# A change to a kernel

A Trainium2 kernel in raw Bass. Each change is traced through the code before it is run; then its result is given, and at the end why.

## The inputs

From the reference program:

~~~python
kernel_name = 'mk_adj_ffn_d2_adj_r2_a0d0bd'
~~~

The reference program's inputs, by name, type and shape:

~~~text
x: float32 [5000, 128]
adj: float32 [5000, 5000]
L0_gnn_h0: float32 [5000, 128]
L0_gnn_y: float32 [5000, 16]
L0_ffn_Wr: float32 [128, 8]
L0_ffn_W1s: float32 [128, 512]
L0_ffn_b1s: float32 [512]
L0_ffn_W2s: float32 [512, 128]
L0_ffn_b2s: float32 [128]
L0_ffn_W1p: float32 [8, 128, 512]
L0_ffn_b1p: float32 [8, 512]
L0_ffn_W2p: float32 [8, 512, 128]
L0_ffn_b2p: float32 [8, 128]
L1_gnn_weight: float32 [257, 128]
L1_gnn_bias: float32 [128]
L1_ffn_gate_w: float32 [128, 8]
L1_ffn_gate_b: float32 [8]
L1_ffn_W1: float32 [8, 128, 256]
L1_ffn_b1: float32 [8, 256]
L1_ffn_W2: float32 [8, 256, 128]
L1_ffn_b2: float32 [8, 128]
~~~

## The kernel

This version passes the check below. Parts that the changes do not touch are left out, as marked.

~~~python
from contextlib import ExitStack
import numpy as np
import concourse.bass as bass
from concourse import mybir
ALU = mybir.AluOpType
ACT = mybir.ActivationFunctionType
F32 = mybir.dt.float32
F32R = mybir.dt.float32r
BF16 = mybir.dt.bfloat16
U32 = mybir.dt.uint32
AX = mybir.AxisListType
N = 5000
P = 128
D = 128
CW = 512
CH = -(-N // CW)
NB = CH * CW // P
TB = CW // P
CLS = 16
E = 8
# ... lines 21 to 32 left out
A_STEPS = {"aggregate": 0, "residual": 9, "stats": 10, "var": 11, "power": 12, "norm": 13, "turn": 16,
           "copy": 17, "router": 19, "logits": 20, "exp": (21, 22, 23, 24), "top": (26, 27, 28),
           "turn_mask": 30, "copy_mask": 31, "write_mask": 32, "spread": 2, "high": 38, "low": 40}
TILE = CW
REGION = (CH + 1) * CW
# ... lines 38 to 47 stand in the diff
A_FIRST = {"top": (33, 35, 37), "turn_mask": 39, "copy_mask": 41, "write_mask": 41, "exp": (22, 23, 24, 25)}
Z_FIRST = {}
Z_LAST = {}
class Layer:
    def __init__(self, name, shared, per_expert, down_lag, steps, first, last):
# ... lines 53 to 59 left out
        self.steps, self.first, self.last = steps, {**steps, **first}, {**steps, **last}
# ... lines 61 to 68 left out
        same = [x for x in range(e) if self.down_bank(x) == self.down_bank(e)]
        if same:
            return chunk * self.experts + same[-1] + 1
        same = [x for x in range(self.experts) if self.down_bank(x) == self.down_bank(e)]
        return (chunk - 1) * self.experts + same[-1] + 1
def kernel_body(nc, x_t, adj_in, adj_out, h0_t, y_t, wr0, w1s, b1_0, w2s, b2_0,
                                  w1p, w2p, wg, wg_bias, gate_w, gate_b, w1_1, b1_1, w2_1, b2_1, out):
    ctx = ExitStack()
    place = {}
    def sb(name, shape, dt=F32):
        t = ctx.enter_context(nc.sbuf_tensor(name, shape, dt))
        place[name] = nc.sbuf_base - int(np.prod(shape[1:])) * mybir.dt.size(dt)
        return t
    def over(name, shape, old):
        return nc.alloc_sbuf_tensor_at(name, shape, F32R, offset=place[old])
    def psum(name):
        return ctx.enter_context(nc.psum_tensor(name, [P, CW], F32))
    def sem(name):
        return ctx.enter_context(nc.semaphore(name))
    LA, LZ = Layer("a", 1, 4, 2, A_STEPS, A_FIRST, {}), Layer("b", 0, 2, 4, Z_STEPS, Z_FIRST, Z_LAST)
    xres = sb("xres", [P, NB, D])
# ... lines 90 to 99 left out
    ring = sb("ring", [P, 5, LB * CW])
# ... lines 101 to 108 left out
    absum = sb("absum", [P, CW])
    aggf = sb("aggf", [P, CW])
    xnc = sb("xnc", [P, TB, D])
# ... lines 112 to 146 left out
    red2 = sb("red2", [P, TB])
    maskt = sb("maskt", [E, CW])
    WZ = LZ.hidden * P
# ... lines 150 to 153 left out
    def xnl(b):
        return xnl_chunk(b // TB)[:, b % TB * D:(b % TB + 1) * D]
    adj_over_w2 = over("adj_over_w2", [P, 2, 4, CW], "w2")
    adj_over_m = nc.alloc_sbuf_tensor_at("adj_over_m", [P, 2, CW], F32R, offset=place["m"] + 2 * CW * 4)
    def adj_part(low, b):
# ... lines 159 to 168 stand in the diff
    def late_sb(name, shape, dt=F32, home="mabs"):
        t = nc.alloc_sbuf_tensor_at(name, shape, dt, offset=place[home] + spare[home])
        spare[home] += -(-int(np.prod(shape[1:])) * mybir.dt.size(dt) // 32) * 32
        assert spare[home] <= {"mabs": 2 * CW * 4, "absum": CW * 4}[home]
        return t
    upper = late_sb("upper", [P, P], BF16)
    every = late_sb("every", [P, P], BF16)
    oh = late_sb("oh", [P, TB, E], BF16)
    e1 = late_sb("e1", [P, TB])
    e2 = late_sb("e2", [P, TB])
    pos = late_sb("pos", [P, TB, E])
# ... lines 180 to 186 stand in the diff
    over_limit = late_sb("over_limit", [P, E, CH])
    ntile = late_sb("ntile", [P, E])
    cum = late_sb("cum", [P, E])
    shift = late_sb("shift", [P, E])
    passed = late_sb("passed", [P, TILES, E])
    shifted = late_sb("shifted", [P, TILES, E])
    tile_e = late_sb("tile_e", [P, TILES], F32, "absum")
# ... lines 194 to 200 stand in the diff
    dbank = [psum("d0"), psum("d1")]
    misc = psum("misc")
# ... lines 203 to 209 stand in the diff
    x_landed = [sem(f"x_landed{i}") for i in range(4)]
    weights_landed = sem("weights_landed")
    up_landed = sem("up_landed")
# ... lines 213 to 225 left out
    xn_last_landed = sem("xn_last_landed")
    xn_high = sem("xn_high")
    xn_low, xn_low_odd = sem("xn_low"), sem("xn_low_odd")
# ... lines 229 to 235 stand in the diff
    table_chain = sem("table_chain")
    table_made = sem("table_made")
    xt_landed = [sem(f"xt_landed{i}") for i in range(XT_BUFS)]
    wb_landed = [sem(f"wb_landed{i}") for i in range(WB_BUFS)]
# ... lines 240 to 246 stand in the diff
    aux_landed = sem("aux_landed")
    weights2_landed = sem("weights2_landed")
    graph_weights_landed = sem("graph_weights_landed")
# ... lines 250 to 275 left out
    def wait(eng, s, value):
        if isinstance(value, int) and value <= 0:
            return
        eng.wait_ge(s, value)
# ... lines 280 to 283 left out
    def blks(chunk):
        return bass.ds(chunk * TB, TB)
    def pipeline(eng, iteration, to=CH + 3):
# ... lines 287 to 304 left out
    def add_abs(eng, k, b):
        wait(eng, abs_made, k * NB + b + 1)
        wait(eng, abs_added, k * (NB - 1) + b - 1)
        eng.tensor_tensor(absum[:], mabs[:, b % 2, :], absum[:], ALU.add).then_inc(abs_added, 1)
# ... lines 309 to 323 left out
        return 16 * (DEFER * LOADS // 4 + (k - DEFER) * (LOADS // 2) + l // 2 + 1)
    def y_in(j, c):
        at = (2 * j + c) * CW
# ... lines 327 to 336 stand in the diff
        return part.bitcast(F32) if what == "down" else part
    def tile_bias(t, what, hb=0):
        at = 6 * D + {"up": hb, "down": 2}[what]
        return wb[:, t % WB_BUFS, at:at + 1].bitcast(F32)
    def up_weights(e):
        raw = ffn[:] if e < LA.shared else maskb[:, e - LA.shared, :]
        return raw, slice(e * LA.per_expert * P, (e + 1) * LA.per_expert * P)
# ... lines 344 to 348 left out
    def _(sp):
        def load_x(i):
            sp.dma_start(xres[:, i * 10:(i + 1) * 10, :], x_t[:, i * 10:(i + 1) * 10, :]).then_inc(x_landed[i], 16)
# ... lines 352 to 435 left out
        sp.dma_start(wgs, wg[0:2 * D, :].rearrange("(g d) o -> d g o", g=2)).then_inc(graph_weights_landed, 16)
        sp.dma_start(wedge, wg[2 * D:2 * D + 1, :].to_broadcast([P, D])).then_inc(graph_weights_landed, 16)
        sp.dma_start(wbias, wg_bias.to_broadcast([P, D])).then_inc(graph_weights_landed, 16)
# ... lines 439 to 441 left out
                         ).then_inc(ring2_landed[l % 5], 16)
        for l in range(5, LOADS):
            z_load(0, l)
# ... lines 445 to 451 stand in the diff
            row = sp.value_load(base_u[0:1, e:e + 1], min_val=0, max_val=(e + 1) * REGION - 2 * TILE)
            sp.dma_start(rows_dram[bass.ds(row, 2 * TILE), :].rearrange("(p q) d -> p q d", p=P), null_rows[:]
                         ).then_inc(rows_filled, 16)
        sp.dma_start(rows_dram[NULL_TILE:, :].rearrange("(p q) d -> p q d", p=P), null_rows[:, 0:TILE // P, :]
                     ).then_inc(rows_filled, 16)
        sp.wait_ge(table_made, 1)
# ... lines 458 to 466 stand in the diff
            e = sp.value_load(table[0:1, 1, t:t + 1], min_val=0, max_val=E - 1)
# ... lines 468 to 479 stand in the diff
            for t in range(TB):
                last = pe.transpose(misc[:, t * P:(t + 1) * P], src(t), ident[:])
            last.then_inc(done, 1)
# ... lines 483 to 490 left out
        def down(L, S, j, hb):
            e, part = divmod(hb, L.per_expert)
            d, at, first, last = dbank[L.down_bank(e)], slice(hb * D, (hb + 1) * D), part == 0, part == L.per_expert - 1
# ... lines 494 to 496 left out
            pe.matmul(d[:], w2[:, hb, :], h[:, hb % H_BUFS, :], start=first, stop=last).then_inc(S["down_made"], 1)
# ... lines 498 to 502 left out
        def turn_mask(L, S, j):
            wait(pe, S["mask_made"], j + 1)
            for t in range(TB):
                last = pe.transpose(misc[0:E, t * P:(t + 1) * P], mask[:, t, :], ident[:])
# ... lines 507 to 513 stand in the diff
            flat = oh[:].rearrange("p t e -> p (t e)")
            pe.matmul(misc[:, 0:TB * E], upper[:], flat, start=True, stop=False, skip_group_check=True)
            for d in range(1, TB):
                pe.matmul(misc[:, d * E:TB * E], every[:], flat[:, 0:(TB - d) * E], start=False, stop=False,
                          skip_group_check=True)
            for t in range(TB):
                last = pe.matmul(misc[:, TB * E:(TB + 1) * E], every[:], oh[:, t, :], start=False, stop=t == TB - 1,
                                 skip_group_check=True)
            last.then_inc(rank_made, 1)
        def router(L, S, j, which):
            wait(pe, S["xnf_made"], j + 1)
            for t in range(TB):
                last = pe.matmul(misc[:, t * E:(t + 1) * E], xnf[:, t * P:(t + 1) * P], wr[:, which, :],
                                 start=True, stop=True)
            last.then_inc(S["router_made"], 1)
# ... lines 529 to 535 left out
        def a_iteration(k, agg, mid, run_ffn, end):
            L, S = LA, SA
            for s in range(STEPS):
# ... lines 539 to 546 left out
                if run_ffn:
                    if isinstance(k, int) and k == 2 and s == 0:
                        pe.wait_ge(up_split, LA.experts)
# ... lines 550 to 567 left out
                if mid and s == 1:
# ... lines 569 to 571 left out
                    for t in range(TB):
                        last = pe.matmul(misc[:, t:t + 1], absum[:, t * P:(t + 1) * P], ones[:],
                                         start=True, stop=True)
                    last.then_inc(rowsum_made, 1)
# ... lines 576 to 591 left out
        def z_iteration(k, agg, mid):
            L, S = LZ, SZ
            for s in range(STEPS):
# ... lines 595 to 615 left out
                if mid and s == L.at("product", k):
# ... lines 617 to 621 left out
                    for t in range(TB):
                        pe.matmul(misc[:, t * P:(t + 1) * P], auxf[:, t * P:(t + 1) * P], wgs[:, 0, :],
                                  start=True, stop=False)
                        last = pe.matmul(misc[:, t * P:(t + 1) * P], aggf[:, t * P:(t + 1) * P], wgs[:, 1, :],
                                         start=False, stop=True)
                    last.then_inc(S["agg_turned"], 1)
# ... lines 628 to 634 left out
        def turn_in(t):
            pe.wait_ge(xt_landed[t % XT_BUFS], 16 * (t // XT_BUFS + 1))
            wait(pe, tile_low, t)
            for q in range(TB):
                last = pe.transpose(sbank[0][:, q * P:(q + 1) * P], tile_rows(t)[:, q, :], ident[:])
            last.then_inc(tile_turned, 1)
        def turn_out(t):
            pe.wait_ge(yt_made, t + 1)
            wait(pe, yo_made, t)
            for q in range(TB):
                last = pe.transpose(sbank[1][:, q * P:(q + 1) * P], (ffn, term)[t % 2][:, q * P:(q + 1) * P], ident[:])
            last.then_inc(yt_turned, 1)
        def tile_up_part(t, hb):
            n, u = t * LZ.per_expert + hb, ubank[hb % 2]
            pe.wait_ge(tile_low, t + 1)
            if hb == 0:
                pe.wait_ge(wb_landed[t % WB_BUFS], 16 * (t // WB_BUFS + 1))
# ... lines 652 to 655 left out
        def tile_down_part(t, hb):
# ... lines 657 to 660 left out
            pe.matmul(dbank[t % 2][:], tile_part(t, "down", hb), h[:, n % H_BUFS, :], start=hb == 0,
                      stop=hb == LZ.per_expert - 1).then_inc(tile_down, 1)
# ... lines 663 to 675 left out
    def _(act):
# ... lines 677 to 681 left out
        def y_high_copy(c):
            act.wait_ge(yraw_landed[min(c, 2)], 16 * 4)
            raw, at = y_piece(c)
            act.copy(ysta[:, at], raw).then_inc(y_high, 1)
        def iteration(L, S, k, agg, mid, run_ffn, bias):
            j = k - 1
            for s in range(STEPS):
                if L is LA and isinstance(k, int) and k == 0 and s % Y_BLOCKS == 0 and s // Y_BLOCKS + 1 < Y_PIECES:
                    y_high_copy(s // Y_BLOCKS + 1)
                if L is LA and isinstance(k, int) and k == 1 and 20 <= s < 20 + LA.experts:
                    act.wait_ge(up_landed, 32)
                    raw, at = up_weights(s - 20)
                    act.copy(w1h[:, at], raw).then_inc(up_high, 1)
                    if s == 20:
                        act.wait_ge(small_landed, 16 * 7)
                if L is LZ and agg and s < NB:
                    if isinstance(k, int) and k == 0 and s % TB == 0:
                        c = s // TB
                        act.wait_ge(xn_last_landed if c == CH - 1 else xn_landed, 16)
                        act.copy(xnh[:, c * TB:(c + 1) * TB, :], xn[:, c * TB:(c + 1) * TB, :]).then_inc(xn_high, 1)
# ... lines 702 to 707 left out
                if L is LZ and isinstance(k, int) and k == 0 and s == 5:
                    act.wait_ge(SA["experts_added"], CH * LA.experts)
# ... lines 710 to 713 left out
                if L is LZ and isinstance(k, int) and k == 1 and s == 3:
                    act.wait_ge(up_landed, 48)
                    act.copy(w1h[:, 0:WZ], stage[:, 0:WZ]).then_inc(up_high, 1)
                if L is LZ and isinstance(k, int) and k == 2 and s == 3:
                    act.wait_ge(dispatch_set, 1)
                    act.copy(biases[:, :, 0:2], b1z[:].rearrange("p (e f) -> p e f", e=E))
                    act.copy(biases[:, :, 2:4], b2z[:].unsqueeze(2).to_broadcast([P, E, 2])).then_inc(biases_joined, 1)
                    act.wait_ge(biases_joined, 1)
                    act.wait_ge(up_split, LA.experts + 1)
# ... lines 723 to 728 left out
                if mid and s == L.at("aggregate", k):
                    wait(act, S["agg_blocks"], k * NB)
                    wait(act, S["agg_turned"], j)
                    act.copy(aggf[:], abank[:]).then_inc(S["aggf_made"], 1)
# ... lines 733 to 747 left out
                if mid and L is LA and s == L.at("copy_mask", k):
                    wait(act, S["mask_turned"], j + 1)
                    wait(act, S["mask_written"], 16 * j)
                    act.copy(maskt[:], misc[0:E, :]).then_inc(S["maskt_made"], 1)
                if mid and L is LA and s == L.at("write_mask", k):
                    wait(act, S["maskt_made"], j + 1)
                    act.dma_start(mask_dram[bass.ds(j, 1)].rearrange("o e n -> (o e) n"), maskt[:]
                                  ).then_inc(S["mask_written"], 16)
                if mid and L is LZ and s == L.at("copy_aux", k):
                    wait(act, aux_turned, j + 1)
                    wait(act, S["agg_turned"], j)
                    wait(act, abs_made, CH * NB)
                    act.copy(auxf, misc[:]).then_inc(auxf_made, 1)
                if mid and s == L.at("copy", k):
# ... lines 762 to 770 stand in the diff
                        wait(act, S["up_made"], (k - 1) * L.hidden)
                    act.copy(xnfh[:], xnf[:]).then_inc(S["xnf_high"], 1)
        def spread_mask(L, S, j):
            wait(act, S["mask_written"], 16 * (j + 1))
            wait(act, S["experts_added"], L.experts * j)
            act.wait_ge(up_split, LA.experts)
            act.dma_start(maskb[:].rearrange("p e n -> p (e n)"),
                          mask_dram[bass.ds(j, 1)].rearrange("o e n -> o (e n)")
                          .to_broadcast([P, E * CW])).then_inc(S["maskb_landed"], 16)
        y_high_copy(0)
        pipeline(act, lambda k, agg, mid, run_ffn, end: iteration(LA, SA, k, agg, mid, run_ffn, b1), CH + 2)
        act.wait_ge(SA["down_made"], CH * LA.hidden)
        act.wait_ge(s_made, CH * NB)
        z_pipeline(act, lambda k, agg, mid: iteration(LZ, SZ, k, agg, mid, False, b1z))
        def tile_high_part(t):
            act.wait_ge(tile_turned, t + 1)
            wait(act, tile_up, t * LZ.per_expert)
            act.copy(xnfh[:], sbank[0][:]).then_inc(tile_high, 1)
# ... lines 789 to 794 left out
                act.activation(h[:, n % H_BUFS, :], ubank[hb % 2][:], ACT.Gelu, bias=tile_bias(t, "up", hb)
                               ).then_inc(tile_gelu, 1)
            if t + 1 < TILES:
                tile_high_part(t + 1)
        for j in range(CH):
            act.wait_ge(out_made, j + 1)
            act.dma_start(out[:, j * TB:(j + 1) * TB, :], xres[:, j * TB:(j + 1) * TB, :]).then_inc(out_written, 16)
        act.wait_ge(out_written, 16 * CH)
    @block.vector
    def _(dve):
        def norm_stats(stat_at, src, chain):
            carry(dve, dve_carried)
            for t in range(TB):
                last = dve.bn_stats(stats[:, stat_at + t, :], src(t))
            last.then_inc(chain, 1)
        def norm_var(stat_at, chain, base, var_ready):
            dve.wait_ge(chain, base + 1)
            carry(dve, dve_carried)
            for t in range(TB):
                last = dve.bn_aggr(mv[:, stat_at + t, :], stats[:, stat_at + t, :])
            last.then_inc(chain, 1)
            dve.wait_ge(chain, base + 2)
            dve.tensor_scalar(vareps[:, stat_at:stat_at + TB], mv[:, stat_at:stat_at + TB, 1], LN_EPS, None, ALU.add
                              ).then_inc(var_ready, 1)
        def norm_apply(stat_at, src, dst, rstd_ready, count, done):
            dve.wait_ge(rstd_ready, count)
            for t in range(TB):
                last = dve.tensor_scalar(dst[:, t, :], src(t), mv[:, stat_at + t, 0:1],
                                         rstd[:, stat_at + t:stat_at + t + 1], ALU.subtract, ALU.mult)
            last.then_inc(done, 1)
        def rows_of(j):
            return lambda t: xres[:, bass.ds(j * TB + t, 1), :].rearrange("p o d -> p (o d)")
# ... lines 827 to 830 left out
        def router_logits(S, j, biased):
# ... lines 832 to 834 left out
            if biased:
                dve.tensor_tensor(lg[:], v, gateb[:], ALU.add).then_inc(S["router_chain"], 1)
# ... lines 837 to 839 left out
            dve.tensor_reduce(red2[:], lg[:], AX.X, ALU.max).then_inc(S["router_chain"], 1)
            wait(dve, S["router_chain"], 2 * j + 2)
            dve.tensor_tensor(lg[:], lg[:], spread(red2), ALU.subtract).then_inc(S["lg_made"], 1)
# ... lines 843 to 845 left out
        def top_two(S, j, part, over_all):
            count = [(0, 6, 11)[part]]
            def step(ins):
                count[0] += 1
                ins.then_inc(S["mask_chain"], 1)
                dve.wait_ge(S["mask_chain"], TOP_STEPS * j + count[0])
# ... lines 852 to 857 left out
            if part == 0:
                wait(dve, S["exp_made"], TB * (j + 1))
                if over_all:
                    dve.wait_ge(dispatch_set, 1)
                wait(dve, posn_read if over_all else S["mask_turned"], j)
                one_hot(first, ex, e1 if over_all else red)
                step(dve.scalar_tensor_tensor(ex2[:], first[:], -2.0, ex[:], ALU.mult, ALU.add))
            elif part == 1:
                one_hot(second, ex2, e2 if over_all else red)
            elif over_all:
                dve.tensor_tensor(oh[:], first[:], second[:], ALU.add).then_inc(oh_made, 1)
# ... lines 869 to 876 stand in the diff
                step(dve.tensor_tensor(second[:], second[:], ex[:], ALU.mult))
                step(dve.tensor_reduce(red[:], second[:], AX.X, ALU.add))
                step(dve.reciprocal(red2[:], red[:]))
                assert count[0] == TOP_STEPS
                dve.tensor_tensor(mask[:], second[:], spread(red2), ALU.mult).then_inc(S["mask_made"], 1)
        def place_rows(j):
            def step(ins, at):
                ins.then_inc(place_chain, 1)
                dve.wait_ge(place_chain, 4 * j + at)
            wait(dve, rank_made, j + 1)
            step(dve.tensor_tensor(pos[:], misc[:, 0:TB * E].rearrange("p (t e) -> p t e", t=TB),
                                   base[:].unsqueeze(1).to_broadcast([P, TB, E]), ALU.add), 1)
            if not (isinstance(j, int) and j == CH - 1):
                dve.tensor_tensor(base_u[:], misc[:, TB * E:(TB + 1) * E], base[:], ALU.add).then_inc(base_counted, 1)
            dve.tensor_tensor(base[:], misc[:, TB * E:(TB + 1) * E], base[:], ALU.add).then_inc(posn_read, 1)
            step(dve.tensor_tensor(first[:], pos[:], first[:], ALU.mult), 2)
# ... lines 893 to 898 stand in the diff
            if s == L.at("logits", k):
                router_logits(S, j, biased)
            for part in range(3):
                if s == L.at("top", k)[part]:
                    top_two(S, j, part, biased)
            if L is LA and s == L.at("low", k):
                norm_low(S, j)
            if L is LZ and s == L.at("place", k):
                place_rows(j)
        def add_expert(L, S, j, e, bias):
# ... lines 909 to 912 left out
            if e < L.shared:
                dve.tensor_scalar(ffn[:], d[:], bias[:, e:e + 1], None, ALU.add).then_inc(S["experts_added"], 1)
# ... lines 915 to 926 left out
            dve.tensor_tensor(ffn[:], ffn[:], term[:], ALU.add).then_inc(S["experts_added"], 1)
        def input_stats(i, part):
            if part == 0:
                dve.wait_ge(x_landed[i], 16)
            for b in (i * 10 + 2 * part, i * 10 + 2 * part + 1):
                last = dve.bn_stats(stats0[:, b, :], xres[:, b, :])
            if part == 4:
                last.then_inc(setup_chain, 1)
        def input_var(i):
            piece = slice(i * 10, i * 10 + 10)
            dve.wait_ge(setup_chain, 3 * i + 1)
            for b in range(i * 10, i * 10 + 10):
                last = dve.bn_aggr(mv[:, b, :], stats0[:, b, :])
            last.then_inc(setup_chain, 1)
            dve.wait_ge(setup_chain, 3 * i + 2)
            dve.tensor_scalar(vareps[:, piece], mv[:, piece, 1], LN_EPS, None, ALU.add).then_inc(setup_chain, 1)
        def input_norm(i, part):
            dve.wait_ge(setup_rstd, i + 1)
            for b in (i * 10 + 2 * part, i * 10 + 2 * part + 1):
                last = dve.tensor_scalar(xn[:, b, :], xres[:, b, :], mv[:, b, 0:1], rstd[:, b:b + 1],
                                         ALU.subtract, ALU.mult)
            last.then_inc(xn_ready, 1)
# ... lines 949 to 957 left out
        def a_end(k, s):
            S, j = SA, k - 3
            if s == 5:
                wait(dve, S["ffn_turned"], j + 1)
                dve.tensor_tensor(xres[:, blks(j), :], xres[:, blks(j), :],
                                  misc[:].rearrange("p (t d) -> p t d", t=TB), ALU.add).then_inc(S["end_chain"], 1)
# ... lines 964 to 971 left out
        def a_iteration(k, agg, mid, run_ffn, end):
            L, S = LA, SA
            for s in range(STEPS):
# ... lines 975 to 991 left out
                if agg and s < NB:
# ... lines 993 to 998 left out
                    dve.tensor_tensor(m[:, s % M_BUFS, :], sbank[s % 2][:],
                                      ring[:, in_slot(k, l), (s % LB) * CW:(s % LB + 1) * CW], ALU.mult).then_inc(m_made, 1)
# ... lines 1001 to 1003 left out
                if edges and s % LB == 2 and s < NB:
# ... lines 1005 to 1008 left out
                    dve.tensor_tensor_reduce(late[:, i % 2, 0, :], late[:, i % 2, 0, :], late[:, i % 2, 1, :],
                                             1.0, 0.0, ALU.mult, ALU.add, xpart[:, i:i + 1]).then_inc(late_read, 1)
                if edges and 1 <= s <= NB:
# ... lines 1012 to 1019 left out
                    dve.tensor_tensor_reduce(junk[:, b % 2, :], ring[:, l % 2, piece], ring[:, 2 + l % 2, piece],
                                             1.0, 0.0, ALU.mult, ALU.add, rpart[:, b:b + 1]).then_inc(edges_read, 1)
                if edges and s == NB + 1:
                    wait(dve, edges_read, (k - DEFER + 1) * NB)
                    wait(dve, redge_chain, 3 * (k - DEFER) + 1)
                    dve.tensor_tensor(redge[:], redge[:], rpart[:], ALU.add).then_inc(redge_chain, 1)
                    wait(dve, late_read, (k - DEFER + 1) * XPER)
                    some = redge[:, bass.ds((k - DEFER) * XB, XB)]
                    for c in range(DEFER):
                        wait(dve, redge_chain, 3 * (k - DEFER) + 2 + c)
                        dve.tensor_tensor(some, some, xpart[:, c * XB:(c + 1) * XB], ALU.add).then_inc(redge_chain, 1)
                if mid and s == 2:
# ... lines 1032 to 1037 left out
                    dve.tensor_scalar(rinv[:], rinv[:], 1.0 - ALPHA, None, ALU.mult).then_inc(rl_chain, 1)
                if end:
                    a_end(k, s)
                if mid and s == L.at("residual", k):
# ... lines 1042 to 1048 left out
                    for t in range(TB):
                        row = xres[:, bass.ds(j * TB + t, 1), :].rearrange("p o d -> p (o d)")
                        last = dve.scalar_tensor_tensor(row, misc[:, t * P:(t + 1) * P], rinv[:, t:t + 1], row,
                                                        ALU.mult, ALU.add)
                    last.then_inc(S["mid_chain"], 1)
# ... lines 1054 to 1058 left out
                if mid and s == L.at("norm", k):
                    j = k - 1
                    wait(dve, S["xnc_turned"], j)
# ... lines 1062 to 1067 left out
        def z_iteration(k, agg, mid):
            L, S = LZ, SZ
            for s in range(STEPS):
# ... lines 1071 to 1081 left out
                if mid and s == L.at("bias", k):
                    xs = xres[:, blks(k - 1), :]
# ... lines 1084 to 1087 left out
                if mid and s == L.at("edge", k):
                    j = k - 1
                    wait(dve, S["mid_chain"], 5 * j + 1)
                    for t in range(TB):
                        row = xres[:, bass.ds(j * TB + t, 1), :].rearrange("p o d -> p (o d)")
                        last = dve.scalar_tensor_tensor(row, wedge, redge[:, bass.ds(j * TB + t, 1)], row,
                                                        ALU.mult, ALU.add)
                    last.then_inc(S["mid_chain"], 1)
                if mid and s == L.at("residual", k):
                    j = k - 1
                    xs = xres[:, blks(j), :]
                    wait(dve, S["mid_chain"], 5 * j + 2)
                    wait(dve, S["agg_turned"], j + 1)
                    dve.tensor_tensor(xs, xs, misc[:].rearrange("p (t d) -> p t d", t=TB), ALU.add
                                      ).then_inc(S["mid_chain"], 1)
                if mid and s == L.at("stats", k):
                    wait(dve, S["mid_chain"], 5 * (k - 1) + 3)
                    norm_stats(0, rows_of(k - 1), S["mid_chain"])
                if mid and s == L.at("var", k):
                    norm_var(0, S["mid_chain"], 5 * (k - 1) + 3, S["mid_var"])
                if mid and s == L.at("norm", k):
                    j = k - 1
# ... lines 1110 to 1116 stand in the diff
        def make_table():
            count = [0]
            def step(ins):
                count[0] += 1
                ins.then_inc(table_chain, 1)
                dve.wait_ge(table_chain, count[0])
            def over_tiles(r):
                return r.unsqueeze(1).to_broadcast([P, TILES, E])
            dve.wait_ge(posn_read, CH)
            step(dve.tensor_tensor(ntile[:], base[:], start[:], ALU.subtract))
            step(dve.tensor_tensor(over_limit[:], ntile[:].unsqueeze(2).to_broadcast([P, E, CH]), limit[:], ALU.is_gt))
            step(dve.tensor_reduce(ntile[:], over_limit[:], AX.X, ALU.add))
            step(dve.tensor_copy(cum[:], ntile[:]))
            for e in range(1, E):
                step(dve.tensor_tensor(cum[:, e:e + 1], cum[:, e - 1:e], ntile[:, e:e + 1], ALU.add))
            dve.tensor_scalar(shift[:], ntile[:], -float(TILE), float(REGION), ALU.mult, ALU.add)
            step(dve.tensor_tensor(passed[:], over_tiles(cum[:]), tiles[:].unsqueeze(2).to_broadcast([P, TILES, E]),
                                   ALU.is_le))
            dve.tensor_reduce(tile_e[:], passed[:], AX.X, ALU.add)
            step(dve.tensor_tensor(shifted[:], passed[:], over_tiles(shift[:]), ALU.mult))
            step(dve.tensor_reduce(tile_row[:], shifted[:], AX.X, ALU.add))
            step(dve.scalar_tensor_tensor(tile_row[:], tiles[:], float(TILE), tile_row[:], ALU.mult, ALU.add))
            dve.tensor_scalar(table[:, 0, :], tile_row[:], float(NULL_TILE), None, ALU.min)
            dve.tensor_scalar(table[:, 1, :], tile_e[:], float(E - 1), None, ALU.min).then_inc(table_made, 1)
        def tile_low_part(t):
# ... lines 1142 to 1152 stand in the diff
            if t + 1 < TILES:
                tile_low_part(t + 1)
            if t > 0:
                tile_out(t - 1)
            dve.wait_ge(tile_down, (t + 1) * LZ.per_expert)
            wait(dve, yt_turned, t - 1)
            dve.tensor_scalar((ffn, term)[t % 2][:], dbank[t % 2][:], tile_bias(t, "down"), None, ALU.add
# ... lines 1160 to 1170 stand in the diff
        pool.memset(euler[:], float(np.e))
        pool.memset(ones[:], 1.0)
        pool.iota(prio[:], [[0, TB], [-1, E]], base=E, channel_multiplier=0, allow_small_or_imprecise_dtypes=True)
        pool.memset(ident[:], 0.0).then_inc(ident_zeroed, 1)
        pool.wait_ge(ident_zeroed, 1)
        pool.affine_select(out=ident[:], in_=ident[:], compare_op=ALU.not_equal, fill=1.0, base=0,
                           pattern=[[-1, P]], channel_multiplier=1).then_inc(consts_set, 1)
# ... lines 1178 to 1185 left out
        def exponential(S, j, t):
            if t == 0:
                wait(pool, S["lg_made"], j + 1)
                wait(pool, S["mask_made"] if S is SA else oh_made, j)
            pool.tensor_tensor(ex[:, t, :], euler[:, t, :], lg[:, t, :], ALU.pow).then_inc(S["exp_made"], 1)
        def a_end(k, s):
            if s == 8:
                power(TB, SA["end_var"], SA["end_rstd"], k - 2)
            if s == 11:
                wait(pool, SA["xnext_made"], k - 2)
                carry(pool, pool_carried)
                pool.dma_start(xn_dram[:, blks(k - 3), :], xnext[:]).then_inc(SA["xnext_written"], 16)
        def a_iteration(k, agg, mid, run_ffn, end):
            for s in range(STEPS):
# ... lines 1200 to 1210 left out
                if agg and s == 12:
                    wait(pool, SA["mid_chain"], 4 * (k - 1) + 1)
                    carry(pool, pool_carried)
                    pool.dma_start(aux[:], h0_t[:, blks(k), :]).then_inc(h0_landed, 16)
        pipeline(pool, a_iteration, CH + 2)
        def dispatch_consts():
            pool.wait_ge(rowsum_made, CH)
            pool.memset(every[:], 1.0).then_inc(ones_set, 1)
            pool.wait_ge(ones_set, 1)
            pool.affine_select(out=upper[:], in_=every[:], compare_op=ALU.is_gt, fill=0.0, base=0,
                               pattern=[[1, P]], channel_multiplier=-1)
# ... lines 1222 to 1234 stand in the diff
                    a_end(CH + 2, s)
                    if s == 13:
                        pool.wait_ge(SA["xnext_written"], 16 * CH)
# ... lines 1238 to 1243 left out
                if isinstance(k, int) and k == 1 and s == 4:
                    pool.wait_ge(up_high, LA.experts + 1)
                    pool.wait_ge(up_landed, 48)
                    split_low(pool, w1l[:, 0:WZ], stage[:, 0:WZ], w1h[:, 0:WZ]).then_inc(up_split, 1)
                if mid and s == LZ.at("load_aux", k):
                    wait(pool, aux_turned, k - 1)
                    carry(pool, pool_carried)
                    pool.dma_start(aux[:], xn_dram[:, blks(k - 1), :]).then_inc(aux_landed, 16)
                for t in range(TB):
                    if mid and s == LZ.at("exp", k)[t]:
                        exponential(SZ, k - 1, t)
                if mid and s == LZ.at("power", k):
# ... lines 1256 to 1262 stand in the diff
                    carry(pool, pool_carried)
                    for t in range(TB):
# ... lines 1265 to 1279 stand in the diff
    from concourse import mybir as _mybir
    from concourse.bass_utils import run_bass_kernel_spmd as _run
    a = {k: np.asarray(v) for k, v in inputs.items()}
# ... lines 1283 to 1327 left out
~~~

## The check

Each version is built for the chip and then run in the instruction-level simulator with its race detector on. The run must end, and the outputs must be finite and agree with the reference within bounds. A version can fail by a data race, a semaphore race, a deadlock, NaN or inf, wrong values, a read of memory that it has not written, or a refusal by the build. The simulator fills memory that was never written with NaN and refuses most reads of bytes that still belong to an earlier tile.

## Change 1, to the kernel above

~~~diff
--- before.py
+++ after.py
@@ -38,10 +38,8 @@
 TILES = (2 * CH * CW + E * (TILE - 1)) // TILE
 NULL_TILE = E * REGION
 SLOTS = NULL_TILE + TILE
-ROW = D + 2
-IDC, WTC = D, D + 1
+ROW = D
 XT_BUFS, WB_BUFS, YO_BUFS = 4, 3, 2
-NO_ROW = 2.0
 Z_STEPS = {"bias": 1, "edge": 2, "load_aux": 3, "turn_aux": 7, "copy_aux": 9, "product": 10, "aggregate": 1,
            "residual": 11, "stats": 12, "var": 13, "power": 14, "norm": 16, "turn": 18, "copy": 19, "router": 20,
            "logits": 21, "exp": (23, 25, 27, 29), "top": (31, 32, 34), "rank": 36, "place": 38, "scatter": 40}
@@ -159,10 +157,10 @@
         return adj_over_w2[:, low, b % ADJ_BUFS, :] if b % ADJ_BUFS < 4 else adj_over_m[:, low, :]
     def at_xn(name, shape, dt, offset):
         return nc.alloc_sbuf_tensor_at(name, shape, dt, offset=place["xn"] + offset)
-    xrow = at_xn("xrow", [P, TB, 2, ROW], F32, 0)
-    null_rows = at_xn("null_rows", [P, 2 * TILE // P, ROW], F32, 8 * ROW * 4)
-    xt = at_xn("xt", [P, XT_BUFS, TB, ROW], F32, 8 * ROW * 4)
-    yo = at_xn("yo", [P, YO_BUFS, TB, D], F32, (8 + 4 * XT_BUFS) * ROW * 4)
+    xrow = at_xn("xrow", [P, TB, ROW], F32, 0)
+    null_rows = at_xn("null_rows", [P, 2 * TILE // P, ROW], F32, 4 * ROW * 4)
+    xt = at_xn("xt", [P, XT_BUFS, TB, ROW], F32, 4 * ROW * 4)
+    yo = at_xn("yo", [P, YO_BUFS, TB, D], F32, (4 + 4 * XT_BUFS) * ROW * 4)
     WCOLS = 6 * D + 4
     wb = nc.alloc_sbuf_tensor_at("wb", [P, WB_BUFS, WCOLS], F32R, offset=place["maskb"])
     spare = {"mabs": 0, "absum": 0}
@@ -180,7 +178,8 @@
     base = late_sb("base", [P, E])
     start = late_sb("start", [P, E])
     idx = late_sb("idx", [P, TB, 2], U32)
-    tokid = late_sb("tokid", [P, 2, NB], U32)
+    slot = late_sb("slot", [P, NB, 2], U32)
+    weight = late_sb("weight", [P, NB, 2], F32, "absum")
     limit = late_sb("limit", [P, E, CH])
     tiles = late_sb("tiles", [P, TILES])
     base_u = late_sb("base_u", [P, E], U32)
@@ -194,7 +193,6 @@
     tile_row = late_sb("tile_row", [P, TILES], F32, "absum")
     table = late_sb("table", [P, 2, TILES], U32, "absum")
     biases = late_sb("biases", [P, E, 4], F32, "absum")
-    ids = late_sb("ids", [P, YO_BUFS, TB], U32, "absum")
     sbank = [psum("s0"), psum("s1")]
     abank = psum("agg")
     ubank = [psum("u0"), psum("u1")]
@@ -203,7 +201,7 @@
     mask_dram = nc.dram_tensor("mask_scratch", [CH, E, CW], F32, kind="Internal").ap()
     rows_dram = nc.dram_tensor("rows_scratch", [SLOTS, ROW], F32, kind="Internal").ap()
     blob_dram = nc.dram_tensor("blob_scratch", [E, P, WCOLS], F32, kind="Internal").ap()
-    y_dram = nc.dram_tensor("y_scratch", [2 * P * NB, D], F32, kind="Internal").ap()
+    y_dram = nc.dram_tensor("y_scratch", [SLOTS, D], F32, kind="Internal").ap()
     xn_dram = nc.dram_tensor("xn_scratch", [P, NB, D], F32, kind="Internal").ap()
     consts_set = sem("consts_set")
     ident_zeroed, ones_set, dispatch_set = sem("ident_zeroed"), sem("ones_set"), sem("dispatch_set")
@@ -229,7 +227,6 @@
     adj_high, adj_low = sem("adj_high"), sem("adj_low")
     biases_joined, blob_written = sem("biases_joined"), sem("blob_written")
     oh_made, rank_made, posn_read, idx_made = sem("oh_made"), sem("rank_made"), sem("posn_read"), sem("idx_made")
-    row_doubled = sem("row_doubled")
     rows_scattered, rows_filled = sem("rows_scattered"), sem("rows_filled")
     null_set, base_counted = sem("null_set"), sem("base_counted")
     place_chain = sem("place_chain")
@@ -240,7 +237,7 @@
     tile_turned, tile_high, tile_low = sem("tile_turned"), sem("tile_high"), sem("tile_low")
     tile_up, tile_gelu, tile_down = sem("tile_up"), sem("tile_gelu"), sem("tile_down")
     yt_made, yt_turned, yo_made = sem("yt_made"), sem("yt_turned"), sem("yo_made")
-    y_scattered = [sem(f"y_scattered{i}") for i in range(YO_BUFS)]
+    y_stored = [sem(f"y_stored{i}") for i in range(YO_BUFS)]
     y_landed = [sem(f"y_landed{i}") for i in range(CH)]
     sum_chain = sem("sum_chain")
     out_made = sem("out_made")
@@ -327,10 +324,6 @@
         return ring[:].rearrange("p l n -> p (l n)")[:, at:at + CW].rearrange("p (b d) -> p b d", b=TB)
     def tile_rows(t):
         return xt[:, t % XT_BUFS, :, 0:D]
-    def tile_ids(t):
-        return xt[:, t % XT_BUFS, :, IDC:IDC + 1].bitcast(U32).rearrange("p q o -> p (q o)")
-    def tile_weights(t):
-        return xt[:, t % XT_BUFS, :, WTC:WTC + 1].to_broadcast([P, TB, D])
     def tile_part(t, what, hb):
         at = {"up_high": hb * D, "up_low": (2 + hb) * D, "down": (4 + hb) * D}[what]
         part = wb[:, t % WB_BUFS, at:at + D]
@@ -445,7 +438,7 @@
         with sp.Fori(1, CH) as k:
             for l in range(LOADS):
                 z_load(k, l)
-        sp.wait_ge(null_set, 2)
+        sp.wait_ge(null_set, 1)
         sp.wait_ge(base_counted, CH - 1)
         sp.wait_ge(rows_scattered, 16 * 2 * TB * (CH - 1))
         for e in range(E):
@@ -458,9 +451,14 @@
         sp.wait_ge(rows_filled, 16 * (E + 1))
         sp.wait_ge(blob_written, 16 * 4)
         sp.wait_ge(rows_scattered, 16 * 2 * NB)
+        def store_tile(t):
+            row = sp.value_load(table[0:1, 0, t:t + 1], min_val=0, max_val=SLOTS - TILE)
+            sp.wait_ge(yo_made, t + 1)
+            sp.dma_start(y_dram[bass.ds(row, TILE), :].rearrange("(p q) d -> p q d", q=TB), yo[:, t % YO_BUFS, :, :]
+                         ).then_inc(y_stored[t % YO_BUFS], 16)
         for t in range(TILES):
             row = sp.value_load(table[0:1, 0, t:t + 1], min_val=0, max_val=SLOTS - TILE)
-            wait(sp, yo_made, t - XT_BUFS + 1)
+            wait(sp, tile_turned, t - XT_BUFS + 1)
             sp.dma_start(xt[:, t % XT_BUFS, :, :],
                          rows_dram[bass.ds(row, TILE), :].rearrange("(p q) d -> p q d", q=TB)
                          ).then_inc(xt_landed[t % XT_BUFS], 16)
@@ -468,12 +466,10 @@
             wait(sp, yt_made, t - WB_BUFS + 1)
             sp.dma_start(wb[:, t % WB_BUFS, :].bitcast(F32), blob_dram[bass.ds(e, 1)].rearrange("o p f -> (o p) f")
                          ).then_inc(wb_landed[t % WB_BUFS], 16)
-        for i in range(YO_BUFS):
-            sp.wait_ge(y_scattered[i], 16 * TB * len(range(i, TILES, YO_BUFS)))
-        for j in range(CH):
-            for c in range(2):
-                sp.dma_start(y_in(j, c), y_dram.rearrange("(c p b) d -> c p b d", c=2, p=P)[c, :, j * TB:(j + 1) * TB, :]
-                             ).then_inc(y_landed[j], 16)
+            if t >= WB_BUFS + 1:
+                store_tile(t - WB_BUFS - 1)
+        for t in range(TILES - WB_BUFS - 1, TILES):
+            store_tile(t)
     @block.tensor
     def _(pe):
         def transposes(src, done):
@@ -507,7 +503,7 @@
             last.then_inc(S["mask_turned"], 1)
         def turn_norm(L, S, j):
             wait(pe, S["xnc_made"], j + 1)
-            transposes(lambda t: xnc[:, t, :] if L is LA else xrow[:, t, 0, 0:D], S["xnc_turned"])
+            transposes(lambda t: xnc[:, t, :] if L is LA else xrow[:, t, :], S["xnc_turned"])
         def count_ranks(j):
             pe.wait_ge(dispatch_set, 1)
             wait(pe, oh_made, j + 1)
@@ -762,9 +758,6 @@
                     wait(act, S["xnc_turned"], j + 1)
                     wait(act, S["xnf_split"] if L is LA else S["router_made"], j)
                     act.copy(xnf[:], misc[:]).then_inc(S["xnf_made"], 1)
-                    if L is LZ:
-                        wait(act, S["xnc_made"], j + 1)
-                        act.copy(xrow[:, :, 1, 0:D], xrow[:, :, 0, 0:D]).then_inc(row_doubled, 1)
                 if mid and L is LA and s == L.at("high", k):
                     wait(act, S["xnf_made"], j + 1)
                     if run_ffn:
@@ -869,8 +862,7 @@
                 step(dve.tensor_reduce(red[:], ex[:], AX.X, ALU.add))
                 step(dve.reciprocal(red2[:], red[:]))
                 for c, top in enumerate((e1, e2)):
-                    step(dve.tensor_tensor(xrow[:, :, c, WTC], top[:], red2[:], ALU.mult))
-                    dve.tensor_copy(xrow[:, :, c, IDC].bitcast(U32), tokid[:, c, blks(j)])
+                    step(dve.tensor_tensor(weight[:, blks(j), c], top[:], red2[:], ALU.mult))
                 assert count[0] == TOP_STEPS
             else:
                 step(dve.tensor_tensor(second[:], first[:], second[:], ALU.add))
@@ -893,6 +885,8 @@
             dve.tensor_reduce(e1[:], first[:], AX.X, ALU.add)
             step(dve.tensor_tensor(second[:], pos[:], second[:], ALU.mult), 3)
             step(dve.tensor_reduce(e2[:], second[:], AX.X, ALU.add), 4)
+            dve.tensor_copy(slot[:, blks(j), 0], e1[:])
+            dve.tensor_copy(slot[:, blks(j), 1], e2[:])
             dve.tensor_copy(idx[:, :, 0], e1[:])
             dve.tensor_copy(idx[:, :, 1], e2[:]).then_inc(idx_made, 1)
         def router_parts(L, S, s, k, j, biased):
@@ -1110,7 +1104,7 @@
                     wait(dve, rows_scattered, 16 * 2 * TB * j)
                     if isinstance(k, int) and k == 1:
                         dve.wait_ge(xn_low_odd, CH // 2)
-                    norm_apply(0, rows_of(j), xrow[:, :, 0, 0:D], S["mid_rstd"], j + 1, S["xnc_made"])
+                    norm_apply(0, rows_of(j), xrow, S["mid_rstd"], j + 1, S["xnc_made"])
                 if mid:
                     router_parts(L, S, s, k, k - 1, True)
         z_pipeline(dve, z_iteration)
@@ -1142,11 +1136,10 @@
             dve.wait_ge(tile_high, t + 1)
             dve.tensor_tensor(xnfl[:], sbank[0][:], xnfh[:].bitcast(F32), ALU.subtract).then_inc(tile_low, 1)
         def tile_out(t):
-            wait(dve, y_scattered[t % YO_BUFS], 16 * TB * (t // YO_BUFS))
-            dve.tensor_copy(ids[:, t % YO_BUFS, :], tile_ids(t))
+            wait(dve, y_stored[t % YO_BUFS], 16 * (t // YO_BUFS))
             dve.wait_ge(yt_turned, t + 1)
-            dve.tensor_tensor(yo[:, t % YO_BUFS, :, :], sbank[1][:].rearrange("p (q d) -> p q d", q=TB),
-                              tile_weights(t), ALU.mult).then_inc(yo_made, 1)
+            dve.tensor_copy(yo[:, t % YO_BUFS, :, :], sbank[1][:].rearrange("p (q d) -> p q d", q=TB)
+                            ).then_inc(yo_made, 1)
         make_table()
         tile_low_part(0)
         for t in range(TILES):
@@ -1160,11 +1153,15 @@
                               ).then_inc(yt_made, 1)
         tile_out(TILES - 1)
         for j in range(CH):
-            xs = xres[:, j * TB:(j + 1) * TB, :]
-            dve.wait_ge(y_landed[j], 32)
-            dve.tensor_tensor(xs, xs, y_in(j, 0), ALU.add).then_inc(sum_chain, 1)
-            dve.wait_ge(sum_chain, j + 1)
-            dve.tensor_tensor(xs, xs, y_in(j, 1), ALU.add).then_inc(out_made, 1)
+            dve.wait_ge(y_landed[j], 32 * TB)
+            for c in range(2):
+                if c:
+                    dve.wait_ge(sum_chain, j + 1)
+                for t in range(TB):
+                    b = j * TB + t
+                    last = dve.scalar_tensor_tensor(xres[:, b, :], y_in(j, c)[:, t, :], weight[:, b, c:c + 1], xres[:, b, :],
+                                                    ALU.mult, ALU.add)
+                last.then_inc(out_made if c else sum_chain, 1)
     @block.gpsimd
     def _(pool):
         pool.memset(mhalf[:], -0.5)
@@ -1222,13 +1219,10 @@
             pool.iota(base[:], [[REGION, E]], base=0, channel_multiplier=0, allow_small_or_imprecise_dtypes=True)
             pool.iota(start[:], [[REGION, E]], base=0, channel_multiplier=0, allow_small_or_imprecise_dtypes=True)
             pool.iota(limit[:], [[0, E], [TILE, CH]], base=0, channel_multiplier=0, allow_small_or_imprecise_dtypes=True)
-            pool.iota(tiles[:], [[1, TILES]], base=0, channel_multiplier=0, allow_small_or_imprecise_dtypes=True)
-            pool.iota(tokid[:], [[P * NB, 2], [1, NB]], base=0, channel_multiplier=NB).then_inc(dispatch_set, 1)
+            pool.iota(tiles[:], [[1, TILES]], base=0, channel_multiplier=0, allow_small_or_imprecise_dtypes=True).then_inc(dispatch_set, 1)
             pool.wait_ge(xn_low, CH // 2)
             pool.wait_ge(xn_low_odd, CH // 2)
             pool.memset(null_rows[:], 0.0).then_inc(null_set, 1)
-            pool.wait_ge(null_set, 1)
-            pool.memset(null_rows[:, :, IDC], NO_ROW).then_inc(null_set, 1)
         def z_iteration(k, agg, mid):
             for s in range(STEPS):
                 if isinstance(k, int) and k == 0:
@@ -1256,7 +1250,6 @@
                     power(0, SZ["mid_var"], SZ["mid_rstd"], k)
                 if mid and s == LZ.at("scatter", k):
                     j = k - 1
-                    wait(pool, row_doubled, j + 1)
                     wait(pool, idx_made, j + 1)
                     if isinstance(k, int) and k == CH:
                         pool.wait_ge(rows_filled, 16 * (E + 1))
@@ -1265,15 +1258,17 @@
                         for c in range(2):
                             pool.indirect_dma_start(
                                 out=rows_dram, out_offset=bass.IndirectOffsetOnAxis(ap=idx[:, t, c:c + 1], axis=0),
-                                in_=xrow[:, t, c, :], in_offset=None).then_inc(rows_scattered, 16)
+                                in_=xrow[:, t, :], in_offset=None).then_inc(rows_scattered, 16)
         z_pipeline(pool, z_iteration)
-        for t in range(TILES):
-            pool.wait_ge(yo_made, t + 1)
-            for q in range(TB):
-                pool.indirect_dma_start(
-                    out=y_dram, out_offset=bass.IndirectOffsetOnAxis(ap=ids[:, t % YO_BUFS, q:q + 1], axis=0),
-                    in_=yo[:, t % YO_BUFS, q, :], in_offset=None, bounds_check=2 * P * NB - 1, oob_is_err=False
-                    ).then_inc(y_scattered[t % YO_BUFS], 16)
+        for i in range(YO_BUFS):
+            pool.wait_ge(y_stored[i], 16 * len(range(i, TILES, YO_BUFS)))
+        for j in range(CH):
+            for t in range(TB):
+                for c in range(2):
+                    pool.indirect_dma_start(
+                        out=y_in(j, c)[:, t, :], out_offset=None, in_=y_dram,
+                        in_offset=bass.IndirectOffsetOnAxis(ap=slot[:, j * TB + t, c:c + 1], axis=0)
+                        ).then_inc(y_landed[j], 16)
     ctx.close()
 def kernel(**inputs):
     import concourse.bacc as _bacc
~~~

### Trace

1. The diff in order, no judgement.
 - `ROW` goes from 130 to 128; `IDC`, `WTC` and `NO_ROW` go.
 - `xrow` loses its doubled axis; `null_rows`, `xt` and `yo` move inside `xn`.
 - `slot` replaces `tokid` in "mabs"; `weight` is new in "absum"; `ids` goes.
 - `y_dram` grows to `[SLOTS, D]`.
 - `row_doubled` goes; `y_scattered` becomes `y_stored`.
 - SP waits `null_set` 1, gates `xt` loads on `tile_turned`, and gains `store_tile`; its `y_in` loads go.
 - PE transposes `xrow[:, t, :]`; ACT loses the doubling copy.
 - DVE writes `weight` and `slot`; `tile_out` becomes a copy; the final sum multiplies by `weight`.
 - Pool loses the `tokid` iota and second null memset, scatters `xrow[:, t, :]`, and gathers from `y_dram` by `slot`.

2. Sizes. `CH`=10, `NB`=40, `TB`=4, `TILE`=512, `REGION`=5632, `NULL_TILE`=45056, `SLOTS`=45568. `TILES` = (10240+4088)//512 = 27. In `xn` (40*128*4 = 20480 bytes): `xrow` 0..2048, `null_rows` 2048..6144, `xt` 2048..10240, `yo` 10240..14336. They fit. `slot` is 320 bytes, equal to `tokid`. In "absum", `weight` adds 320 and `ids` frees 32; with 128+128+224+128 the sum is 928 of 2048. Space closes.

3. Does `null_rows` clobber live `xn` or `xt`? The memset follows `xn_low` and `xn_low_odd` at `CH // 2`. The `xt` loads follow `rows_filled` 16*(E+1), so the null reads have landed. Closed.

4. Is `xrow` overwritten while a scatter or transpose reads it? `norm_apply` waits `rows_scattered` 16*2*TB*j: j=1 gives 128, the 8 scatters of chunk 0. Those waited `idx_made`, downstream of the router and so of the transpose. `idx_made` also comes after `xnc_made`, so removing `row_doubled` loses no needed order: its copy was the only writer of `xrow` outside DVE. Closed.

5. Does `weight` get written while `absum` is in use? Its first write follows `dve.wait_ge(dispatch_set, 1)`, and the pool's constants follow `rowsum_made` at CH, the last matmul read of `absum`. The step count is still two per part, matching `TOP_STEPS`. `e1` and `e2` are read before `place_rows` reuses them. Closed.

6. `slot`: the reduce into `e1` comes before step 3 and its wait, and `e2` is step 4, so both copies read finished values. The integer conversion is the one that `idx` uses. `idx_made` is on the last copy. All 40 blocks are written before the final gathers.

7. `xt` reuse. Load t waits `tile_turned` t-3, meaning tile t-4 has been transposed out of slot t%4. No DVE reader remains since `tile_ids` and `tile_weights` are gone. t=4 waits 1, t=26 waits 23. Closed.

8. Does SP deadlock? At t=4, SP waits `yt_made` 2 for the weights, then `store_tile(0)` waits `yo_made` 1. DVE order is `tile_out(0)`, then `yt_made` 2, so it is already there. `tile_out(2)` waits `y_stored[0]` 16, raised by store 0, and is needed for `yt_made` 4, which SP wants at t=6, after store 0. At the end, stores 23..26 run in order; `tile_out(26)` waits `y_stored[0]` 16*13 = 208, raised by stores 0..24. No cycle.

9. Are `y_stored` waits ambiguous? Store t cannot issue before `tile_out(t)` passed its wait, so each parity has one store in flight. Pool ends with 16*14 and 16*13, both full totals. `y_landed[j]` gets 8 gathers, 128 = 32*TB. Closed.

10. Final sum. Four `scalar_tensor_tensor` for c=0 raise `sum_chain` once; c=1 waits j+1, so the in-place `xres` read is ordered. `weight[:, b, c:c + 1]` is a legal `[P, 1]` scalar, all SBUF operands start at partition 0. `y_in` data comes through pool gathers issued after every store; its ring bytes are past their Z readers because DVE and ACT had moved to tiles.

11. Do stores hit distinct `y_dram` rows? The row comes from `table[0:1, 0, t:t + 1]`. For real tiles `tile_row` is region start plus a tile offset, disjoint. For t at or above the total of used tiles, all eight experts are passed: tile_row = 512*t + 8*5632 - 512*total, at least 45056, and `ALU.min` with `NULL_TILE` clamps it to 45056. So every unused tile has the same row.

12. How many unused tiles are there? 10240 assignments need 20 full tiles plus rounding by up to eight experts. Ordinary counts give about 24 used tiles, leaving about three, say t=24, 25, 26, all at 45056. The bound of 27 is reached only with adverse remainders; a total of 25 or less leaves at least two.

13. Are those stores ordered? Store 25 waits only `yo_made` 26. `tile_out(25)` waits `y_stored[1]` 192, which is stores up to 23. Store 24 raises `y_stored[0]`, which DVE first awaits in `tile_out(26)`. So stores 24 and 25 both write `y_dram` rows 45056..45567 with no wait between them. Both are on the SP queue, but the Trainium skill's DMA page says two DMAs through one queue are not ordered in their writes; only the completion semaphore orders them. Stores 25 and 26 have the same gap. The old code had no such overlap: `NO_ROW` ids failed `bounds_check` and were dropped.

14. Would the values suffer? The null rows are zeros and both tiles use expert 7, so equal bytes are written and no `slot` points there. The numbers remain right; only the overlap of unordered writes is at issue. Used rows in `y_dram` are all stored before the gathers.

15. Weighing. The buffers, counts and semaphores close. The open point is step 13: whole-tile stores of several unused tiles into one DRAM tile, alternating between two semaphores, nothing ordering neighbours. It depends on the draw leaving two unused tiles, which is likely, and on the detector following DRAM writes by their actual rows and not taking the queue as an order. The forecast is a data race in `y_dram` at the null tile, with a pass as the serious alternative.

Verdict before the run: it fails with a data race (chance of passing: 42 in 100).

### Result

The version failed with a data race.

~~~text
RaceCondition: Single-core race (core 0)
WRITE(y_scratch) without proper synchronization with prior op WRITE(y_scratch) that updates y_stored0 to 208, but this WRITE only waited on y_stored0 >= 192. Both are SDMA packets (numbered per (queue, engine) ring, over the whole run, in the order their producers registered them): prior is packets on HWDGE queue of SP (qSPDynamicHW) engines 0,1,2,3,4,5,6,7,8,9,10,11,12,13,14,15 (#597 on engine 0); current is packets on HWDGE queue of SP (qSPDynamicHW) engines 0,1,2,3,4,5,6,7,8,9,10,11,12,13,14,15 (#598 on engine 0): same ring (engine 0), but no packet from #597 up to (not including) #598 carr [cut]
Prior Instruction I-1920 :  SP DMACopy out=[dt.float32@y_scratch_set:R[SP_tmp_1918][[512, 128], [1, 512]], R64[SP_bcreg1_lo:SP_bcreg1_hi]] in=[dt.float32@yo_54_set:[[1024, 128], [1, 512]], R64[SP_bcreg1_lo:SP_bcreg1_hi]] queue=qSPDynamicHW mode=Copy oob_is_err=True cce_op=AluOpType.bypass single_packet=False ant_dge_precooked=True  update:S[y_stored0]+=16
Current Instruction I-1935 :  SP DMACopy out=[dt.float32@y_scratch_set:R[SP_tmp_1933][[512, 128], [1, 512]], R64[SP_bcreg1_lo:SP_bcreg1_hi]] in=[dt.float32@yo_54_set+512:[[1024, 128], [1, 512]], R64[SP_bcreg1_lo:SP_bcreg1_hi]] queue=qSPDynamicHW mode=Copy oob_is_err=True cce_op=AluOpType.bypass single_packet=False ant_dge_precooked=True  update:S[y_stored1]+=16
~~~

## Trying a fix

Step 13 found it. I-1920 is store 24, raising `y_stored0` to 208; I-1935 is store 25, raising `y_stored1`. The message's 192 is on `y_stored0`, known through `tile_out(24)`; step 13's 192 is on `y_stored1`. The message is cut at "carr". Each store needs its predecessor's full count.

~~~diff
--- before.py
+++ after.py
@@ -455,4 +455,5 @@
             row = sp.value_load(table[0:1, 0, t:t + 1], min_val=0, max_val=SLOTS - TILE)
             sp.wait_ge(yo_made, t + 1)
+            wait(sp, y_stored[(t - 1) % YO_BUFS], 16 * ((t - 1) // YO_BUFS + 1))
             sp.dma_start(y_dram[bass.ds(row, TILE), :].rearrange("(p q) d -> p q d", q=TB), yo[:, t % YO_BUFS, :, :]
                          ).then_inc(y_stored[t % YO_BUFS], 16)
~~~

Store 25 now waits `y_stored[0]` at 208, and store 26 waits `y_stored[1]` at 208, so all stores to the null tile are chained. At t=0 the value is 0 and `wait` skips it. Each awaited store was issued earlier by SP, so no cycle arises, and no further increment can be in flight. No space changes. The remaining risk is a fault in the final gathers or weighted sum that the stop hid. Chance of passing: 87 in 100.

The patched version passed the check.

The run confirms that ordering adjacent stores ends the race; the patched version was not run on a chip. The patch adds more order than needed. "Each store needs its predecessor's full count" is true only where the two share rows: used tiles go to disjoint rows, yet their stores now wait too. The overlap of neighbouring stores is given up, and the rest of the change is kept. The printed code shows no other place to mend.

## Why change 1 failed

The deciding rule is in the message and in the Trainium skill's DMA page: sharing a queue or ring does not order two writes; the page's remedy is a wait on the first DMA's completion semaphore. The first kernel scattered by token id, and `bounds_check` with `oob_is_err=False` dropped the `NO_ROW` rows.

By the code the chip's result would be unharmed (not run): equal bytes are written, and no `slot` value points there. Only the checker objects.

The trace in hindsight. The forecast was right, by the true cause; steps 11 and 13 decided it. Step 5 is false in one detail that does not bear on the fault: `top_two` starts its parts at counts 0, 6 and 11, so a part has more than two steps. It is the loop over `e1` and `e2` that takes two, before and after the change, so the total still matches `TOP_STEPS`. Step 12's count of about 24 used tiles was a guess; the reported pair fits a total of 24. The result settles that doubt, and also whether the detector resolves register-held DRAM rows and whether it takes the SP queue as an order. Step 10's claim that the ring's Z readers are past rested on left-out lines. The failing run did not test it; the patched version ran through the gathers and passed.

To carry over. When a row-wise scatter that drops padding rows becomes a whole-tile store at a clamped, table-driven row, work out the row of every unused tile. If several share one, look for a completion wait between their stores, even where the bytes written are equal.
